# A change to a kernel

A Trainium2 kernel in raw Bass. Each change is traced through the code before it is run; then its result is given, and at the end why.

## The inputs

From the reference program:

~~~python
kernel_name = 'mk_adaln_attn_ffn_d1_seqx_r8_ba4d8b'
~~~

The reference program's inputs, by name, type and shape:

~~~text
x: float32 [8, 128, 512]
itok_B_0_23: int32 [8]
itok_B_4_50: int32 [8]
L0_cond_W: float32 [512, 512]
L0_cond_b: float32 [512]
L0_cond_lora_As: float32 [32, 512, 16]
L0_cond_lora_Bs: float32 [32, 16, 512]
L0_attn_scales_q: float32 [4, 4096]
L0_attn_scales_k: float32 [4, 1024]
L0_attn_scales_v: float32 [4, 1024]
L0_attn_scales_o: float32 [32, 512]
L0_attn_qw_q: int32 [512, 4096]
L0_attn_qw_k: int32 [512, 1024]
L0_attn_qw_v: int32 [512, 1024]
L0_attn_qw_o: int32 [4096, 512]
L0_cond2_A: float32 [64, 512, 16]
L0_cond2_B: float32 [64, 16, 512]
L0_ffn_gamma: float32 [512]
L0_ffn_beta: float32 [512]
L0_ffn_w1: float32 [512, 512]
L0_ffn_b1: float32 [512]
L0_ffn_w3: float32 [512, 512]
L0_ffn_b3: float32 [512]
~~~

## The kernel

This version passes the check below. Parts that the changes do not touch are left out, as marked.

~~~python
import concourse.bass as bass
from concourse import mybir
from contextlib import ExitStack
import numpy as np
# ... lines 5 to 10 stand in the diff
AX = mybir.AxisListType
P = 128
B = 8
D = 512
T = B * P
C = D // P
NH, NKV = 32, 8
REP = NH // NKV
R = 16
HALF = T // 2
HB = B // 2
ZERO = 8.0
# ... lines 23 to 28 stand in the diff
K_ID, K_COS, K_SIN, K_TRI, K_ONE, K_BLK = 0, P, 2 * P, 3 * P, 4 * P, 5 * P
K_MAG, K_PAR, K_END = K_BLK + B, K_BLK + B + 1, K_BLK + B + 3
def shape_constants():
    t = np.zeros((P, K_END), np.float32)
    t[:, K_ID:K_ID + P] = np.eye(P, dtype=np.float32)
    inv = (np.float32(1.0) / np.power(np.float32(10000.0), np.arange(0, P, 2, dtype=np.float32) / np.float32(P)))
    ang = (np.arange(P, dtype=np.float32)[None, :] * inv.astype(np.float32)[:, None]).astype(np.float32)
    t[:, K_COS:K_COS + P] = np.concatenate([np.cos(ang), np.cos(ang)], 0)
    t[:, K_SIN:K_SIN + P] = np.concatenate([-np.sin(ang), np.sin(ang)], 0)
# ... lines 38 to 44 stand in the diff
          low_a, low_b, gamma, beta, w1, b1, w3, b3, out):
    const_dram = nc.inline_tensor(shape_constants(), name="shape_constants").ap()
    ctx = ExitStack()
    with ctx:
        ctx.enter_context(nc.allow_non_contiguous_dma(reason="a bias of 512 values, one per partition"))
        def sb(name, shape, dt=F32):
            return ctx.enter_context(nc.sbuf_tensor(name, shape, dt))
        def sem(name):
            return ctx.enter_context(nc.semaphore(name))
        consts = sb("consts", [P, K_END])
        ident, ones = consts[:, K_ID:K_ID + P], consts[:, K_ONE:K_ONE + P]
        cos, sin = consts[:, K_COS:K_COS + P], consts[:, K_SIN:K_SIN + P]
        low_mask = consts[:, K_BLK:K_BLK + B]
# ... lines 58 to 63 stand in the diff
        h_hi = sb("h_hi", [P, C, T], F32R)
        h_lo = sb("h_lo", [P, C, T], F32R)
        ctx_hi = sb("ctx_hi", [P, 2, T], F32R)
        ctx_lo = sb("ctx_lo", [P, 2, T], F32R)
        wkv_i = sb("wkv_i", [P, 2, C, P], I32)
        wkv = sb("wkv", [P, 2, C, P], F32R)
        wq_i = sb("wq_i", [P, C, REP * P], I32)
        wq = sb("wq", [P, 2, C, P], F32R)
        wo_i = sb("wo_i", [P, 2, D], I32)
        wo = sb("wo", [P, 2, D], F32R)
        stage = sb("stage", [P, 4, HALF])
# ... lines 75 to 84 left out
        probs = sb("probs", [P, 2, 2, HALF])
# ... lines 86 to 98 left out
        rows = sb("rows", [P, 3, D])
        w_q = sb("w_q", [P, 4, D], BF16)
        y_qT = sb("y_qT", [P, 2, 2, C, P], BF16)
# ... lines 102 to 104 left out
        low_gT = sb("low_gT", [P, D])
# ... lines 106 to 114 left out
        nA = qT[:, 1, 0:C * P].rearrange("p (c n) -> p c n", c=C)
        nB = qT[:, 1, C * P:C * P + D]
        uT = kT[:, :]
        w_nat = [probs[:, i, j, :] for i in range(2) for j in range(2)] + [swap_q[:, 0, :], swap_q[:, 1, :], swap_k[:, 0, :], swap_k[:, 1, :]]
        w_rounded = [w_q[:, k, :] for k in range(4)] + [y_qT[:, m, k, :, :].rearrange("p c n -> p (c n)") for m in range(2) for k in range(2)]
        diag = probsT[:, :, :]
        sc_nat = rope_c[:, 0, :]
        so_nat = rope_c[0:NH, 1, :]
        low_h = kT[:, 0:2 * P]
        q_flat = qT[:, :, :].rearrange("p a (b i) -> p (a b) i", i=D)
# ... lines 125 to 131 stand in the diff
        var = sb("var", [P, B])
        std = sb("std", [P, B])
        rstd = sb("rstd", [P, 3, B])
        y_max = sb("y_max", [P, 2, B])
        y_scale = sb("y_scale", [P, 2, B])
        y_inv = sb("y_inv", [P, 2, B])
        pair = [ctx.enter_context(nc.psum_tensor(f"pair{n}", [P, 2, HALF], F32)) for n in range(3)]
        flow = [ctx.enter_context(nc.psum_tensor(f"flow{n}", [P, HALF], F32)) for n in range(2)]
        banks = [pair[n // 2][:, n % 2, :] for n in range(6)] + [flow[0][:, :], flow[1][:, :]]
        d_const, d_la, d_na, d_bias = sem("d_const"), sem("d_la"), sem("d_na"), sem("d_bias")
# ... lines 142 to 148 left out
        d_out = [sem("d_out0"), sem("d_out1")]
# ... lines 150 to 168 left out
        scores_done, negmax_done = sem("scores_done"), sem("negmax_done")
        exp_done, inv_done, probs_done = sem("exp_done"), sem("inv_done"), sem("probs_done")
        probsT_done, probsT_kept = sem("probsT_done"), sem("probsT_kept")
        pv_done, ctx_kept, ctx_split = sem("pv_done"), sem("ctx_kept"), sem("ctx_split")
        so_set, mask_made, table_set = sem("so_set"), sem("mask_made"), sem("table_set")
        lowh_done, lowh_kept, low_done = sem("lowh_done"), sem("lowh_kept"), sem("low_done")
        low_summed, low_mean, low_centred, low_scaled = sem("low_summed"), sem("low_mean"), sem("low_centred"), sem("low_scaled")
        squares_done = sem("squares_done")
        var_done, std_done, ln_done = sem("var_done"), sem("std_done"), sem("ln_done")
        scaled_done, b3_added = sem("scaled_done"), sem("b3_added")
# ... lines 179 to 191 stand in the diff
                  [(Q, 0), (O, 1), (Q, 1), (Q, 2), (Q, 3), (K, 2), (O, 2), (O, 3), (K, 3), (O, 0)],
                  [(Q, 0), (O, 1), (Q, 1), (Q, 2), (Q, 3), (V, 0), (V, 1), (O, 2), (O, 3), (V, 2), (O, 0)],
                  [(Q, 0), (O, 1), (Q, 1), (Q, 2), (Q, 3), (V, 3), (O, 2), (O, 3), (O, 0)]]
        STEPS = [(h, s) for h in range(REP) for s in PERIOD[h]]
        SKIPPED = 3
        def present(h, s, first, last):
            if first and h == 0 and s[0] == O and s[1] > 0:
                return False
            return not (last and (s[0] in (K, V) or s[0] == Q and h >= 2))
        def by_act(s):
# ... lines 202 to 229 left out
            if first:
                return None
            return [(t[0] - REP, t[1]) for t in STEPS if pair_of(*t) == pair_of(h, s, last)][-1]
        STEPS_LOOP = steps_by(NKV - 1, REP - 1, (O, 0), False, True)
        DRAINS_LOOP = drains_by(NKV - 1, REP - 1, (O, 0), False, True)
        Q_PAIRS = [pair[0], pair[1], pair[2], pair[0]]
        V_PAIRS = [pair[1], pair[2], pair[0], pair[1]]
        TAIL_PAIR = {1: 0, 2: 2, 3: 1}
        STRIP = 2 * R
        STRIPS = [slice(STRIP * q, STRIP * q + STRIP) for q in range(HB)]
# ... lines 240 to 251 stand in the diff
            body(0, True, False)
            with eng.Fori(1, NKV - 1) as g:
                body(g, False, False)
            body(NKV - 1, False, True)
        def wait(eng, s, n):
            if not isinstance(n, int) or n > 0:
                eng.wait_ge(s, n)
        half = [slice(0, HALF), slice(HALF, T)]
        def linear_bank(k):
            return banks[k]
# ... lines 262 to 269 left out
        def seq(b):
            return slice(b * P, (b + 1) * P)
# ... lines 272 to 277 left out
        def _(sp):
# ... lines 279 to 324 left out
            for m, row in enumerate((gamma, beta, b1)):
                sp.dma_start(rows[:, m, :], row.partition_broadcast(P)).then_inc(d_rows, 16)
# ... lines 327 to 352 left out
            for b in range(B):
                if b < LATE_OUT:
                    sp.wait_ge(out_made, b + 1)
                else:
                    sp.wait_ge(out_late, b - LATE_OUT + 1)
                sp.dma_start(out[b, :, :], y_out[:, b % 2, :]).then_inc(d_out[b % 2], 16)
            for s in d_out:
                sp.wait_ge(s, 16 * (B // 2))
        @block.gpsimd
        def _(pool):
            for c in range(C):
                pool.dma_start(W_nat[c], W[seq(c), :]).then_inc(d_w[c], 16)
# ... lines 365 to 369 left out
            pool.dma_start(bias_col[:, :], bias.rearrange("(c p) -> p c", p=P)).then_inc(d_bias, 16)
# ... lines 371 to 377 left out
            def early_part(table, source, into, f, done):
                pool.tensor_tensor(per_seq(into[:, f, :]), per_seq(source), on_each_seq(table), ALU.mult).then_inc(done, 1)
            def early_add(count, f, target, parts, done):
                pool.wait_ge(early_cos, count)
                pool.wait_ge(early_sin, count)
                pool.tensor_tensor(target[:, half[f]], parts[0][:, f, :], parts[1][:, f, :], ALU.add).then_inc(done, 1)
# ... lines 384 to 398 left out
            def body(g, first, last):
                for h in range(REP):
                    n = REP * g + h
                    ahead = not (last and h == 3)
                    def q_part(table, source, into, ready, done, f):
                        pool.wait_ge(*ready)
                        wait(pool, q_roped, 2 * n + f + 1)
                        pool.tensor_tensor(per_seq(into[:, f, :]), per_seq(source[:, f, :]), on_each_seq(table), ALU.mult).then_inc(done, 1)
# ... lines 407 to 411 left out
                    def q_add(f):
                        pool.wait_ge(q_cos, 2 * n + f + 1)
                        pool.wait_ge(q_sin, 2 * n + f + 1)
                        pool.tensor_tensor(qT[:, (h + 1) % 2, half[f]], rope_c[:, f, :], rope_s[:, f, :], ALU.add).then_inc(q_roped, 1)
                    def k_cosine(f):
                        pool.wait_ge(swapped_k, 32 * g + 32)
                        pool.tensor_tensor(per_seq(raw_k[:, f, :]), per_seq(raw_k[:, f, :]), on_each_seq(cos), ALU.mult).then_inc(k_cos, 1)
                    def k_sine(f):
                        pool.wait_ge(swapped_k, 32 * g + 32)
                        pool.tensor_tensor(per_seq(swap_k[:, f, :]), per_seq(swap_k[:, f, :]), on_each_seq(sin), ALU.mult).then_inc(k_sin, 1)
                    def k_add(f):
# ... lines 423 to 425 left out
                        pool.tensor_tensor(kT[:, half[f]], raw_k[:, f, :], swap_k[:, f, :], ALU.add).then_inc(k_roped, 1)
                    def normalise(f):
                        pool.wait_ge(inv_done, 2 * n + f + 1)
                        pr = per_seq(probs[:, 0, f, :])
                        pool.tensor_tensor(pr, pr, rowinv[:, f, :].unsqueeze(2).broadcast_to([P, HB, P]), ALU.mult).then_inc(probs_done, 1)
# ... lines 431 to 452 left out
                            k_add(1)
                    if ahead:
                        if not (first and h == 0):
                            pool.wait_ge(dve_drained, drains_by(g, h, (O, 3), first, last))
                        pool.tensor_copy(so_now[:, (h + 1) % 2:(h + 1) % 2 + 1, :], so_cols[:, bass.ds(n + 1, 1), :]).then_inc(so_set, 1)
                    if not (last and h >= 1):
                        copy_scale((h + 1) % 2, n + 3, q_scale_set)
                    if h == 0 and not last:
                        copy_scale(3, NH + NKV + 1 + g, v_scale_set)
            over_groups(pool, body)
# ... lines 463 to 480 stand in the diff
            def load_x(f):
                for b in range(HB * f, HB * f + HB):
                    act.dma_start(x_nat[b], x[b, :, :]).then_inc(d_x[b], 16)
            load_x(0)
            act.dma_start(consts[:, P:K_END], const_dram[:, P:K_END]).then_inc(d_tables, 16)
            load_x(1)
            def load_ff(k):
                act.dma_start(w_nat[k], (w1, w3)[k // C][seq(k % C), :]).then_inc(d_ff[k], 16)
            for k in range(C):
                load_ff(k)
            act.wait_ge(d_const, 16)
            act.activation(std[:, 0:1], ident[:, 0:1], ACT.Exp).then_inc(table_set, 1)
            def keep_x(b, bank):
                act.wait_ge(xT_done, b + 1)
                act.activation(accT[:, :, seq(b)], bank.rearrange("p (c n) -> p c n", c=C), ACT.Copy).then_inc(xT_act, 1)
            for c in range(0, C, 2):
                keep_x(c, banks[c])
                act.wait_ge(WT_done, c + 1)
                act.activation(WT[:, :, seq(c)], banks[4 + c].rearrange("p (c n) -> p c n", c=C), ACT.Copy).then_inc(WT_act, 1)
            def keep_weights(k):
                m, oc = k // C, k % C
                act.wait_ge(ffT_done, k // 2 + 1)
                act.activation(ffT[:, m, :, oc * P:(oc + 2) * P].rearrange("p c (k n) -> p c k n", k=2),
                               banks[7 - k // 2 % 2].bitcast(BF16).rearrange("p (k c n) -> p c k n", k=2, c=C),
                               ACT.Copy).then_inc(ffT_kept, 1)
            def keep_upper(k):
                f, c = k // C, k % C
                act.wait_ge(lin_done, k + 1)
                act.activation(h_hi[:, c, half[f]], linear_bank(k), ACT.Identity, bias=bias_col[:, c:c + 1]).then_inc(hi_made, 1)
# ... lines 510 to 520 left out
            def dequant(dst, src, made):
                act.activation(dst, src, ACT.Copy, bias=-ZERO).then_inc(made, 1)
# ... lines 523 to 529 left out
            def early(kind, u, f, n=0):
                act.wait_ge(early_proj, 4 * u + 1)
                act.activation(early_home(kind, f), banks[0], ACT.Copy,
                               scale=sc_now[:, scale_slot(kind, n), 0:1]).then_inc(early_first, 1)
            def early_wide(kind, u, into, n=0):
                act.wait_ge(early_proj, 4 * u + 1)
                act.activation(flat(raw(kind)[:, :, :]), flat(into[:, :, :]), ACT.Copy,
                               scale=sc_now[:, scale_slot(kind, n), 0:1]).then_inc(early_first, 1)
            def exps(n, f, bank):
                act.wait_ge(negmax_done, 2 * n + f + 1)
                for b in range(HB):
                    e = act.activation(probs[:, 0, f, seq(b)], bank[:, seq(b)], ACT.Exp,
                                       bias=negmax[:, f, b:b + 1], accum_out=rowsum[:, f, b:b + 1])
# ... lines 543 to 554 left out
            for m in range(2):
                act.wait_ge(ffrow_done, m + 1)
                act.activation(ff_row[:, m, :], banks[4 + m], ACT.Copy).then_inc(ffrow_kept, 1)
# ... lines 558 to 562 left out
            act.activation(low_bT[:, :, :], banks[7].rearrange("p (c n) -> p c n", c=C), ACT.Copy).then_inc(lowT_kept, 1)
            act.wait_ge(lowT_done, 2)
            act.activation(low_aT[:, :], banks[4], ACT.Copy).then_inc(lowT_kept, 1)
# ... lines 566 to 571 left out
            for f in range(2):
                act.wait_ge(vT_done, f + 1)
                act.activation(v_now[:, HB * f:HB * f + HB, :], per_seq(banks[4 + f]), ACT.Copy).then_inc(v_kept, 1)
            def body(g, first, last):
                for h in range(REP):
                    n = REP * g + h
                    def drain_first(kind, n):
                        act.wait_ge(step_done, steps_by(g, h, (kind, 0), first, last))
                        act.activation(flat(raw(kind)[:, :, :]), flat(pair[pair_of(h, (kind, 0), last)][:, :, :]), ACT.Copy,
                                       scale=sc_now[:, scale_slot(kind, h), 0:1]).then_inc(act_drained, 1)
                    def keep_turned(f):
                        act.wait_ge(probsT_done, 2 * n + f + 1)
                        act.activation(probsT[:, f, :], flow[f][:, :], ACT.Copy).then_inc(probsT_kept, 1)
                    def keep_values(turned, f):
                        act.wait_ge(vT_done, 2 * turned + f + 1)
                        act.activation(v_now[:, HB * f:HB * f + HB, :], per_seq(flow[f][:, :]), ACT.Copy).then_inc(v_kept, 1)
                    def keep_upper_context(f):
                        act.wait_ge(pv_done, 2 * n + f + 1)
                        act.activation(ctx_hi[:, h % 2, half[f]], flow[f][:, :], ACT.Copy).then_inc(ctx_kept, 1)
# ... lines 591 to 626 left out
            act.activation(low_sum[:, 1:2], low_sum[:, 0:1], ACT.Copy, scale=-1.0 / D).then_inc(low_mean, 1)
            act.wait_ge(low_mean, 1)
            act.activation(low_aT[:, :], low_aT[:, :], ACT.Identity, bias=low_sum[:, 1:2]).then_inc(low_centred, 1)
            act.activation(std[:, 0:1], ident[:, 0:1], ACT.Sqrt).then_inc(table_set, 1)
            act.wait_ge(d_rows, 64)
            for c in range(C):
                act.wait_ge(lowh_done, HB * (c + 1))
                act.activation(accT[:, c, :], accT[:, c, :], ACT.Identity, bias=b3_col[:, c:c + 1]).then_inc(b3_added, 1)
            for k in range(HB, B):
                act.wait_ge(low_done, k + 1)
                act.activation((rope_c, rope_s)[k % 2][:, k // 2 % 2, :], banks[LOW_ORDER[k]], ACT.Square, accum_out=squares[:, k - HB:k - HB + 1]).then_inc(squares_done, 1)
            act.wait_ge(var_done, 1)
            act.activation(std[:, :], var[:, :], ACT.Sqrt).then_inc(std_done, 1)
# ... lines 640 to 689 stand in the diff
            def link(ins):
                own[0] += 1
                ins.then_inc(dve_own, 1)
                dve.wait_ge(dve_own, own[0])
            dve.wait_ge(d_const, 16)
            dve.tensor_copy(ident_b[:, :], ident).then_inc(consts_made, 1)
            def quantise_weights(k):
                m, c = k // C, k % C
                src, scale, inv = w_nat[k], ff_scale[:, m, c:c + 1], ff_inv[:, m, c:c + 1]
                dve.wait_ge(d_ff[k], 16)
                link(dve.tensor_reduce(inv, src, AX.X, ALU.max, apply_absolute_value=True))
                link(dve.tensor_scalar(scale, inv, 1.0 / QMAX, TINY, ALU.mult, ALU.max))
                link(dve.reciprocal(inv, scale))
                link(dve.tensor_scalar(src, src, inv, MAGIC, ALU.mult, ALU.add))
                link(dve.tensor_scalar(src, src, MAGIC + QMAX, MAGIC - QMAX, ALU.min, ALU.max))
                dve.tensor_scalar(w_rounded[k], src, MAGIC, None, ALU.subtract).then_inc(ffq_made, 1)
                dve.tensor_scalar(diag[:, m, seq(c)], ident, scale, None, ALU.mult).then_inc(diag_made, 1)
            def keep_x(b, bank):
                dve.wait_ge(xT_done, b + 1)
                dve.tensor_copy(accT[:, :, seq(b)], bank.rearrange("p (c n) -> p c n", c=C)).then_inc(xT_dve, 1)
            for c in range(1, C, 2):
                keep_x(c, banks[c])
                dve.wait_ge(WT_done, c + 1)
                dve.tensor_copy(WT[:, :, seq(c)], banks[4 + c].rearrange("p (c n) -> p c n", c=C)).then_inc(WT_dve, 1)
            def keep_scales():
                dve.wait_ge(scT_done, 1)
                dve.tensor_scalar(sc_cols[:, 0:NH, :], banks[6][:, 0:P].rearrange("p (g h) -> p h g", g=C), SCALE, None, ALU.mult).then_inc(scT_kept, 1)
# ... lines 717 to 722 left out
            def keep_lora_rows(f):
                dve.wait_ge(u_done, f + 1)
                dve.tensor_tensor(per_seq(uT[:, half[f]]), per_seq(banks[4 + f]),
                                  lora_mask[:, HB * f:HB * f + HB].unsqueeze(2).broadcast_to([P, HB, P]),
                                  ALU.mult).then_inc(u_kept, 1)
            def keep_rest(k):
                f, c = k // C, k % C
                dve.wait_ge(hi_made, k + 1)
                dve.scalar_tensor_tensor(out=h_lo[:, c, half[f]], in0=linear_bank(k), scalar=bias_col[:, c:c + 1],
                                         in1=h_hi[:, c, half[f]], op0=ALU.add, op1=ALU.subtract).then_inc(lo_made, 1)
            dve.wait_ge(d_tables, 16)
            dve.tensor_scalar(lora_mask[:, :], low_mask, 2.0, None, ALU.mult).then_inc(mask_made, 1)
# ... lines 735 to 751 left out
            def early_groups(kind, u, f, n=0):
                into = early_home(kind, f)
                dve.wait_ge(early_first, u + 1)
                for j in range(1, C):
# ... lines 756 to 758 left out
                    dve.scalar_tensor_tensor(out=into, in0=banks[j], scalar=sc_now[:, scale_slot(kind, n), j:j + 1], in1=into,
                                             op0=ALU.mult, op1=ALU.add).then_inc(early_added, 1)
            def early_wide(kind, u, pairs, n=0):
                into = flat(raw(kind)[:, :, :])
                dve.wait_ge(early_first, u + 1)
                for j in range(1, C):
# ... lines 765 to 767 left out
                    dve.scalar_tensor_tensor(out=into, in0=flat(pairs[j][:, :, :]), scalar=sc_now[:, scale_slot(kind, n), j:j + 1],
                                             in1=into, op0=ALU.mult, op1=ALU.add).then_inc(early_added, 1)
            def maxima(n, f, last_head=False):
                dve.wait_ge(scores_done, 2 * n + f + 1)
                dve.tensor_reduce(negmax[:, f, :], per_seq(score_bank(f, last_head)), AX.X, ALU.max, negate=True).then_inc(negmax_done, 1)
# ... lines 773 to 785 left out
            def body(g, first, last):
                for h in range(REP):
# ... lines 788 to 791 left out
                    def drain(kind, j):
# ... lines 793 to 801 left out
                        dve.scalar_tensor_tensor(out=into, in0=flat(pair[pair_of(h, (kind, j), last)][:, :, :]),
                                                 scalar=sc_now[:, scale_slot(kind, h), j:j + 1], in1=into,
                                                 op0=ALU.mult, op1=ALU.add).then_inc(dve_drained, 1)
                    def add_output(c):
# ... lines 806 to 812 left out
                        a = accT[:, c, :]
                        dve.scalar_tensor_tensor(out=a, in0=flat(pair[pair_of(h, (O, c), last)][:, :, :]),
                                                 scalar=so_now[:, (h if c == 0 else h - 1) % 2, c:c + 1],
                                                 in1=a, op0=ALU.mult, op1=ALU.add).then_inc(dve_drained, 1)
# ... lines 817 to 843 left out
                    if last and h == 0:
                        dve.tensor_reduce(low_sum[:, 0:1], low_aT[:, :], AX.X, ALU.add).then_inc(low_summed, 1)
# ... lines 846 to 855 left out
            for i, c in enumerate(range(1, C)):
                dve.wait_ge(step_done, STEPS_LOOP + i + 1)
                dve.wait_ge(dve_drained, drains_by(NKV - 1, REP - 1, (O, c), False, True))
                a = accT[:, c, :]
                dve.scalar_tensor_tensor(out=a, in0=flat(pair[TAIL_PAIR[c]][:, :, :]), scalar=so_now[:, (NH - 1) % 2, c:c + 1],
                                         in1=a, op0=ALU.mult, op1=ALU.add).then_inc(dve_drained, 1)
            dve.wait_ge(lowh_done, HB * C)
            dve.tensor_tensor(low_h.rearrange("p (j n) -> p j n", j=2), flow[0][:, 0:2 * P].rearrange("p (j n) -> p j n", j=2),
                              parity.unsqueeze(2).broadcast_to([P, 2, P]), ALU.mult).then_inc(lowh_kept, 1)
            evens = [LOW_ORDER[k] for k in range(HB)]
            for k, b in enumerate(evens):
                dve.wait_ge(low_done, k + 1)
# ... lines 868 to 873 stand in the diff
                    link(ins)
            by_parity = var[:, :].rearrange("p (q j) -> p j q", j=2)
            dve.tensor_scalar(by_parity[:, 0, :], moments[:, :, 1].rearrange("p (q j) -> p j q", j=2)[:, 0, :], EPS, None, ALU.add)
            dve.wait_ge(squares_done, HB)
            link(dve.tensor_scalar(by_parity[:, 1, :], squares[:, :], 1.0 / D, EPS, ALU.mult, ALU.add))
            dve.tensor_scalar(rstd[:, 2, :], var[:, :], 0.5, None, ALU.mult).then_inc(var_done, 1)
            dve.wait_ge(std_done, 1)
            link(dve.reciprocal(rstd[:, 0, :], std[:, :]))
            link(dve.tensor_tensor(rstd[:, 1, :], rstd[:, 0, :], rstd[:, 0, :], ALU.mult))
            link(dve.tensor_tensor(rstd[:, 1, :], rstd[:, 1, :], rstd[:, 2, :], ALU.mult))
# ... lines 884 to 937 stand in the diff
            def turn_x(b, bank):
                pe.wait_ge(d_x[b], 16)
                for c in range(C):
                    mm = pe.transpose(bank[:, seq(c)], x_nat[b][:, seq(c)], ident)
                mm.then_inc(xT_done, 1)
            def lora_rows(f):
                for c in range(C):
                    mm = pe.matmul(banks[4 + f], lA[:, c, :], accT[:, c, half[f]], start=(c == 0), stop=(c == C - 1))
                mm.then_inc(u_done, 1)
            for o in range(C):
                turn_x(o, banks[o])
                pe.wait_ge(d_w[o], 16)
                for c in range(C):
                    mm = pe.transpose(banks[4 + o][:, seq(c)], W_nat[o][:, seq(c)], ident)
                mm.then_inc(WT_done, 1)
            def turn_scales():
                pe.wait_ge(xT_act, 4)
                pe.wait_ge(d_sc, 64)
                pe.transpose(banks[6][:, 0:P], sc_nat[:, 0:P], ident)
                for j in range(2):
                    a = P + C * NKV * j
                    pe.transpose(banks[6][:, a:a + C * NKV], sc_nat[0:C * NKV, (1 + j) * P:(2 + j) * P],
                                 ident[0:C * NKV, 0:C * NKV])
                for c in range(C):
                    a = P + 2 * C * NKV + NH * c
                    mm = pe.transpose(banks[6][:, a:a + NH], so_nat[:, seq(c)], ident[0:NH, 0:NH])
                mm.then_inc(scT_done, 1)
            def turn_weights(k):
# ... lines 966 to 969 left out
                for i in range(2):
                    for c in range(C):
                        mm = pe.transpose(bank[:, (i * C + c) * P:(i * C + c + 1) * P], w_rounded[k + i][:, seq(c)], ident_b[:, :])
                mm.then_inc(ffT_done, 1)
            def linear(k):
                f, o = k // C, k % C
                for c in range(C):
                    pe.matmul(linear_bank(k), WT[:, c, seq(o)], accT[:, c, half[f]], start=(c == 0), stop=False)
            def linear_lora(k):
                f, o = k // C, k % C
                pe.wait_ge(u_kept, f + 1)
                pe.matmul(linear_bank(k), lB[:, seq(o)], uT[:, half[f]], start=False, stop=True).then_inc(lin_done, 1)
# ... lines 982 to 1014 left out
            def scores(f, par, bank):
                pe.matmul(bank, ident_b[:, :], on_each_seq(tri_b[:, :]), start=True, stop=False)
                for b in range(HB):
                    t = seq(HB * f + b)
                    mm = pe.matmul(bank[:, seq(b)], qT[:, par, t], kT[:, t], start=False, stop=(b == HB - 1))
                mm.then_inc(scores_done, 1)
            def turn_values(f, bank):
                for b in range(HB):
                    mm = pe.transpose(bank[:, seq(b)], raw_v[:, f, seq(b)], ident)
                mm.then_inc(vT_done, 1)
            def double_step(into, w, upper, lower):
                for f in range(2):
                    pe.matmul(into[:, f, :], w, upper[:, half[f]], start=True, stop=False)
                    mm = pe.matmul(into[:, f, :], w, lower[:, half[f]], start=False, stop=True)
                mm.then_inc(step_done, 1)
            def early_wide(kind, j, into):
                w = wkv[:, 1, j, :] if kind == V else wq[:, 1, j, :]
                for f in range(2):
                    pe.matmul(into[:, f, :], w, h_hi[:, j, half[f]], start=True, stop=False)
                    mm = pe.matmul(into[:, f, :], w, h_lo[:, j, half[f]], start=False, stop=True)
                mm.then_inc(early_proj, 1)
# ... lines 1036 to 1060 left out
            for c in range(C):
                mm = pe.transpose(banks[7][:, seq(c)], nB[:, seq(c)], ident)
            mm.then_inc(lowT_done, 1)
            pe.wait_ge(ffrow_kept, 2)
            for c in range(C):
                mm = pe.transpose(banks[4][:, seq(c)], nA[:, c, :], ident)
            mm.then_inc(lowT_done, 1)
# ... lines 1068 to 1089 left out
            def body(g, first, last):
                for h in range(REP):
# ... lines 1092 to 1110 left out
                    def output(c):
# ... lines 1112 to 1118 left out
                        double_step(pair[pair_of(h, (O, c), last)], wo[:, slot, seq(c)], ctx_hi[:, slot, :], ctx_lo[:, slot, :])
                    def turn_probs(f):
# ... lines 1121 to 1123 left out
                        for b in range(HB):
                            mm = pe.transpose(flow[f][:, seq(b)], probs[:, 0, f, seq(b)], ident)
                        mm.then_inc(probsT_done, 1)
                    def context(f):
# ... lines 1128 to 1130 left out
                        for b in range(HB):
                            mm = pe.matmul(flow[f][:, seq(b)], v_now[:, HB * f + b, :], probsT[:, f, seq(b)],
                                           start=(b == 0), stop=(b == HB - 1), skip_group_check=True)
                        mm.then_inc(pv_done, 1)
# ... lines 1135 to 1198 left out
            for c in range(1, C):
# ... lines 1200 to 1202 left out
                double_step(pair[TAIL_PAIR[c]], wo[:, slot, seq(c)], ctx_hi[:, slot, :], ctx_lo[:, slot, :])
            for c in range(C):
                pe.wait_ge(dve_drained, DRAINS_LOOP + c)
                for q in range(HB):
                    mm = pe.matmul(flow[0][STRIPS[q], 0:2 * P], low_bT[:, c, STRIPS[q]], accT[:, c, two_seqs(q)],
                                   start=(c == 0), stop=(c == C - 1), skip_group_check=True)
                    mm.then_inc(lowh_done, 1)
            pe.wait_ge(lowh_kept, 1)
            pe.wait_ge(low_centred, 1)
            for b in LOW_ORDER:
                pe.matmul(banks[b], low_h[STRIPS[b // 2], seq(b % 2)], low_aT[STRIPS[b // 2], :],
                          start=True, stop=True).then_inc(low_done, 1)
# ... lines 1215 to 1267 stand in the diff
        'L0_ffn_beta', 'L0_ffn_w1', 'L0_ffn_b1', 'L0_ffn_w3', 'L0_ffn_b3']
def kernel(**inputs):
    import concourse.bacc as bacc
    from concourse.bass_utils import run_bass_kernel_spmd
    nc = bacc.Bacc("TRN2", target_bir_lowering=False, num_devices=1)
    arrays, args = {}, []
    for name in _INS:
        a = np.ascontiguousarray(inputs[name])
        arrays[f"in_{name}"] = a
        args.append(nc.dram_tensor(f"in_{name}", a.shape, mybir.dt.from_np(a.dtype), kind="ExternalInput").ap())
# ... lines 1278 to 1281 left out
~~~

## The check

Each version is built for the chip and then run in the instruction-level simulator with its race detector on. The run must end, and the outputs must be finite and agree with the reference within bounds. A version can fail by a data race, a semaphore race, a deadlock, NaN or inf, wrong values, a read of memory that it has not written, or a refusal by the build. The simulator fills memory that was never written with NaN and refuses most reads of bytes that still belong to an earlier tile. The race detector takes semaphore waits and drains, with what follows from them, as order. Queue order serves between TensorE's matmuls and transposes, except in the row-tile case below; on another engine it does not order a compute instruction's write after an earlier compute instruction's read, whatever the distance. It also counts as data races, when nothing orders them, two engines on one PSUM bank and 32-partition quadrant, reads included; two matmuls from different row tiles of one tiling mode into one bank and quadrant; and two Pool instructions in which different Q7 cores both read or both write the same 16 partitions, the cores being counted from each operand's start partition. A wait on an engine's compute instruction covers its earlier compute instructions. Most reads of SBUF or PSUM bytes last written under another tensor's name are refused, padding included.

## Change 1, to the kernel above

~~~diff
--- before.py
+++ after.py
@@ -5,6 +5,7 @@
 F32 = mybir.dt.float32
 F32R = mybir.dt.float32r
 BF16 = mybir.dt.bfloat16
+F16 = mybir.dt.float16
 I32 = mybir.dt.int32
 ALU = mybir.AluOpType
 ACT = mybir.ActivationFunctionType
@@ -23,6 +24,8 @@
 SCALE = float(1.0 / np.sqrt(np.float32(P)))
 MASKED = -3.0e38
 MAGIC = 12582912.0
+HALF_ZERO = 1536.0
+HALF_MAGIC = MAGIC + 26112.0
 QMAX = 127.0
 EPS = 1e-5
 TINY = 1e-8
@@ -38,7 +41,7 @@
     t[:, K_TRI:K_TRI + P] = np.where(np.arange(P)[:, None] >= np.arange(P)[None, :], 0.0, MASKED)
     t[:, K_ONE:K_ONE + P] = 1.0
     t[:, K_BLK:K_BLK + B] = np.arange(P)[:, None] // R == np.arange(B)[None, :]
-    t[:, K_MAG] = MAGIC
+    t[:, K_MAG] = HALF_MAGIC
     t[:, K_PAR:K_PAR + 2] = np.arange(P)[:, None] // R % 2 == np.arange(2)[None, :]
     return t
 def build(nc, x, ids_a, ids_b, W, bias, lora_a, lora_b, sc_q, sc_k, sc_v, sc_o, qw_q, qw_k, qw_v, qw_o,
@@ -58,6 +61,7 @@
         magic = consts[:, K_MAG:K_MAG + 1]
         parity = consts[:, K_PAR:K_PAR + 2]
         ident_b = sb("ident_b", [P, P], BF16)
+        ident_h = sb("ident_h", [P, P], F16)
         tri_b = sb("tri_b", [P, P], BF16)
         lora_mask = sb("lora_mask", [P, B])
         accT = sb("accT", [P, C, T])
@@ -125,7 +129,6 @@
         y_ln = eight
         resid = [q_flat[:, b, :] for b in range(4)] + [WT[:, b, :] for b in range(4)]
         y_tmp, y_h, y_g, y_out = (raw_q, raw_k), rope_c, rope_s, probsT
-        y_q = w_q[:, :, :].rearrange("p (m s) n -> p m s n", m=2)
         ids = sb("ids", [1, 2, B], I32)
         stats = sb("stats", [P, B, 6])
         moments = sb("moments", [P, B, 2])
@@ -179,13 +182,12 @@
         resT_done, res_kept = sem("resT_done"), sem("res_kept")
         top_found = [sem("y1_top_found"), sem("y2_top_found")]
         rounded = [sem("y1_rounded"), sem("y2_rounded")]
-        clipped = [sem("y1_clipped"), sem("y2_clipped")]
-        yq_made = [sem("y1q_made"), sem("y2q_made")]
         yT_done = [sem("y1T_done"), sem("y2T_done")]
         yT_kept = [sem("y1T_kept"), sem("y2T_kept")]
         ff_done = [sem("ff1_done"), sem("ff2_done")]
         ff_scaled = [sem("ff1_scaled"), sem("ff2_scaled")]
-        b1_added, b1_late, gelu_done = sem("b1_added"), sem("b1_late"), sem("gelu_done")
+        b1_added, gelu_done = sem("b1_added"), sem("gelu_done")
+        stats_done, half_made = sem("stats_done"), sem("half_made")
         out_made, out_late = sem("out_made"), sem("out_late")
         Q, K, V, O = "q", "k", "v", "o"
         PERIOD = [[(Q, 0), (O, 1), (Q, 1), (Q, 2), (Q, 3), (K, 0), (O, 2), (O, 3), (K, 1), (O, 0)],
@@ -240,12 +242,14 @@
         LOW_ORDER = [2 * q + j for j in range(2) for q in range(HB)]
         def two_seqs(q):
             return slice(2 * q * P, (2 * q + 2) * P)
-        SCALED, RESID = banks[0], [banks[7], banks[1], banks[6]]
-        LATE_B1, LATE_OUT = B - 2, B - 3
-        def turned_rows(m, b):
-            return banks[2 + b % 2][:, m * C * P // 2:(m + 1) * C * P // 2].bitcast(BF16)
+        SCALED, RESID = [banks[0], banks[2]], banks[4]
+        LATE_OUT = 4
+        def turned_rows(m):
+            return banks[1 + 2 * m][:, 0:C * P // 2].bitcast(F16)
         def layer_bank(m, b):
-            return banks[((4, 5), (1, 6))[m][b % 2]]
+            return banks[((5, 5), (6, 7))[m][b % 2]]
+        def rounded_rows(m, b):
+            return y_tmp[m][:, b % 2, :].bitcast(F16).rearrange("p (n h) -> p n h", h=2)[:, :, 0]
         def score_bank(f, last_head):
             return pair[2][:, f, :] if last_head else flow[f][:, :]
         def over_groups(eng, body):
@@ -463,18 +467,28 @@
             pool.wait_ge(d_rows, 64)
             pool.wait_ge(low_centred, 1)
             pool.tensor_tensor(low_gT[:, :], low_aT[:, :], rows[:, 0, :], ALU.mult).then_inc(low_scaled, 1)
-            for i in range(2, LATE_OUT + 5):
-                if i < LATE_B1 + 2:
-                    b = i - 2
-                    pool.wait_ge(ff_scaled[0], b + 1)
-                    pool.tensor_tensor(y_h[:, b % 2, :], y_h[:, b % 2, :], rows[:, 2, :], ALU.add).then_inc(b1_added, 1)
-                if i >= 5:
-                    b = i - 5
-                    pool.wait_ge(res_kept, b + 1)
-                    pool.wait_ge(ff_scaled[1], b + 1)
-                    if b >= 2:
-                        pool.wait_ge(d_out[b % 2], 16 * (b // 2))
-                    pool.tensor_tensor(y_out[:, b % 2, :], probs[:, 0, b % 2, :], resid[b], ALU.add).then_inc(out_made, 1)
+            pool.tensor_copy(ident_h[:, :], ident).then_inc(half_made, 1)
+            def add_bias(b):
+                pool.wait_ge(ff_scaled[0], b + 1)
+                pool.tensor_tensor(y_h[:, b % 2, :], y_h[:, b % 2, :], rows[:, 2, :], ALU.add).then_inc(b1_added, 1)
+            def add_residual(b):
+                pool.wait_ge(ff_scaled[1], b + 1)
+                pool.wait_ge(res_kept, b + 1)
+                if b >= 2:
+                    pool.wait_ge(d_out[b % 2], 16 * (b // 2))
+                pool.tensor_tensor(y_out[:, b % 2, :], probs[:, 0, b % 2, :], resid[b], ALU.add).then_inc(out_made, 1)
+            add_bias(0)
+            add_bias(1)
+            add_bias(2)
+            add_bias(3)
+            add_bias(4)
+            add_bias(5)
+            add_residual(0)
+            add_bias(6)
+            add_residual(1)
+            add_bias(7)
+            add_residual(2)
+            add_residual(3)
         @block.scalar
         def _(act):
             act.dma_start(consts[:, 0:P], const_dram[:, 0:P]).then_inc(d_const, 16)
@@ -640,50 +654,69 @@
             act.activation(y_inv[:, 1, 0:1], ident[:, 0:1], ACT.Gelu).then_inc(table_set, 1)
             def keep_residual(b):
                 act.wait_ge(resT_done, b + 1)
-                act.activation(resid[b], RESID[b % 3], ACT.Copy).then_inc(res_kept, 1)
+                act.activation(resid[b], RESID, ACT.Copy).then_inc(res_kept, 1)
             def keep_yT(m, b):
                 act.wait_ge(yT_done[m], b + 1)
-                act.activation(y_qT[:, m, b % 2, :, :],
-                               turned_rows(m, b).rearrange("p (c n) -> p c n", c=C),
-                               ACT.Copy).then_inc(yT_kept[m], 1)
-            def round_rows(m, b, src):
+                act.activation(y_qT[:, m, b % 2, :, :], turned_rows(m).rearrange("p (c n) -> p c n", c=C),
+                               ACT.Copy, bias=-HALF_ZERO).then_inc(yT_kept[m], 1)
+            def round_rows(m, b):
                 act.wait_ge(top_found[m], b + 1)
-                if b >= 2:
-                    act.wait_ge(yq_made[m], b - 1)
+                src = y_g[:, b % 2, :] if m else y_ln[b]
                 act.activation(y_tmp[m][:, b % 2, :], src, ACT.Identity, bias=magic,
                                scale=y_inv[:, m, b:b + 1]).then_inc(rounded[m], 1)
-            def take_magic(m, b):
-                act.wait_ge(clipped[m], b + 1)
+            def gelu_rows(b):
+                act.wait_ge(b1_added, b + 1)
                 if b >= 2:
-                    act.wait_ge(yT_done[m], b - 1)
-                act.activation(y_q[:, m, b % 2, :], y_tmp[m][:, b % 2, :], ACT.Copy, bias=-MAGIC).then_inc(yq_made[m], 1)
-            def gelu_rows(b):
-                if b < LATE_B1:
-                    act.wait_ge(b1_added, b + 1)
-                else:
-                    act.wait_ge(b1_late, b - LATE_B1 + 1)
-                if b >= 2:
-                    act.wait_ge(top_found[1], b - 1)
                     act.wait_ge(rounded[1], b - 1)
                 act.activation(y_g[:, b % 2, :], y_h[:, b % 2, :], ACT.Gelu).then_inc(gelu_done, 1)
-            for i in range(B + 3):
-                if i < B:
-                    round_rows(0, i, y_ln[i])
-                if i < 3:
-                    for b in range(3 * i, min(3 * i + 3, B)):
-                        keep_residual(b)
-                if 2 <= i < B + 2:
-                    gelu_rows(i - 2)
-                if i >= 3:
-                    round_rows(1, i - 3, y_g[:, (i - 3) % 2, :])
-                if i < B:
-                    take_magic(0, i)
-                if i >= 3:
-                    take_magic(1, i - 3)
-                if i < B:
-                    keep_yT(0, i)
-                if i >= 3:
-                    keep_yT(1, i - 3)
+            keep_residual(0)
+            round_rows(0, 0)
+            keep_residual(1)
+            keep_yT(0, 0)
+            round_rows(0, 1)
+            keep_residual(2)
+            round_rows(0, 2)
+            keep_yT(0, 1)
+            round_rows(0, 3)
+            keep_residual(3)
+            keep_yT(0, 2)
+            gelu_rows(0)
+            round_rows(0, 4)
+            keep_yT(0, 3)
+            round_rows(0, 5)
+            gelu_rows(1)
+            keep_yT(0, 4)
+            round_rows(1, 0)
+            keep_residual(4)
+            round_rows(1, 1)
+            gelu_rows(2)
+            keep_yT(0, 5)
+            keep_yT(1, 0)
+            round_rows(0, 6)
+            gelu_rows(3)
+            keep_yT(1, 1)
+            round_rows(1, 2)
+            keep_yT(0, 6)
+            keep_residual(5)
+            round_rows(0, 7)
+            gelu_rows(4)
+            round_rows(1, 3)
+            keep_yT(0, 7)
+            keep_yT(1, 2)
+            gelu_rows(5)
+            round_rows(1, 4)
+            keep_yT(1, 3)
+            keep_residual(6)
+            gelu_rows(6)
+            round_rows(1, 5)
+            keep_yT(1, 4)
+            round_rows(1, 6)
+            gelu_rows(7)
+            keep_yT(1, 5)
+            keep_residual(7)
+            round_rows(1, 7)
+            keep_yT(1, 6)
+            keep_yT(1, 7)
         @block.vector
         def _(dve):
             own = [0]
@@ -868,6 +901,8 @@
                 ins = dve.bn_stats(stats[:, b, :], banks[b])
                 if k == HB - 1:
                     link(ins)
+                else:
+                    ins.then_inc(stats_done, 1)
             for b in evens:
                 ins = dve.bn_aggr(moments[:, b, :], stats[:, b, :])
                 if b == evens[-1]:
@@ -884,54 +919,75 @@
             link(dve.tensor_scalar(rstd[:, 1, :], rstd[:, 1, :], -1.0, 1.5, ALU.mult, ALU.add))
             link(dve.tensor_tensor(rstd[:, 0, :], rstd[:, 0, :], rstd[:, 1, :], ALU.mult))
             dve.wait_ge(d_rows, 64)
-            def find_top(m, b, src):
+            def norm(b):
+                dve.wait_ge(scaled_done, b + 1)
+                dve.scalar_tensor_tensor(out=y_ln[b], in0=SCALED[b % 2], scalar=rstd[:, 0, b:b + 1], in1=rows[:, 1, :],
+                                         op0=ALU.mult, op1=ALU.add).then_inc(ln_done, 1)
+            def find_top(m, b):
+                if m:
+                    dve.wait_ge(gelu_done, b + 1)
+                else:
+                    dve.wait_ge(ln_done, b + 1)
                 top = y_max[:, m, b:b + 1]
-                link(dve.tensor_reduce(top, src, AX.X, ALU.max, apply_absolute_value=True))
+                link(dve.tensor_reduce(top, y_g[:, b % 2, :] if m else y_ln[b], AX.X, ALU.max, apply_absolute_value=True))
                 link(dve.tensor_scalar(y_scale[:, m, b:b + 1], top, 1.0 / QMAX, TINY, ALU.mult, ALU.max))
                 dve.reciprocal(y_inv[:, m, b:b + 1], y_scale[:, m, b:b + 1]).then_inc(top_found[m], 1)
-            def clip(m, b):
-                dve.wait_ge(rounded[m], b + 1)
-                t = y_tmp[m][:, b % 2, :]
-                dve.tensor_scalar(t, t, MAGIC + QMAX, MAGIC - QMAX, ALU.min, ALU.max).then_inc(clipped[m], 1)
-            def scale_product(m, b, out):
+            def scale_product(m, b):
                 dve.wait_ge(ff_done[m], b + 1)
+                if m and 2 <= b < LATE_OUT + 2:
+                    dve.wait_ge(out_made, b - 1)
+                out = probs[:, 0, b % 2, :] if m else y_h[:, b % 2, :]
                 dve.scalar_tensor_tensor(out=out, in0=layer_bank(m, b), scalar=y_scale[:, m, b:b + 1],
                                          in1=ff_row[:, m, :], op0=ALU.mult, op1=ALU.mult).then_inc(ff_scaled[m], 1)
-            def norm(b):
-                dve.wait_ge(scaled_done, b + 1)
-                dve.scalar_tensor_tensor(out=y_ln[b], in0=SCALED, scalar=rstd[:, 0, b:b + 1], in1=rows[:, 1, :],
-                                         op0=ALU.mult, op1=ALU.add).then_inc(ln_done, 1)
-                dve.wait_ge(ln_done, b + 1)
-                find_top(0, b, y_ln[b])
+            def add_residual(b):
+                dve.wait_ge(ff_scaled[1], b + 1)
+                dve.wait_ge(res_kept, b + 1)
+                dve.wait_ge(d_out[b % 2], 16 * (b // 2))
+                dve.tensor_tensor(y_out[:, b % 2, :], probs[:, 0, b % 2, :], resid[b], ALU.add).then_inc(out_late, 1)
             norm(0)
-            for i in range(B + 5):
-                if 2 <= i < B + 2:
-                    b = i - 2
-                    if b >= 2:
-                        dve.wait_ge(gelu_done, b - 1)
-                    scale_product(0, b, y_h[:, b % 2, :])
-                    if b >= LATE_B1:
-                        dve.wait_ge(ff_scaled[0], b + 1)
-                        dve.tensor_tensor(y_h[:, b % 2, :], y_h[:, b % 2, :], rows[:, 2, :], ALU.add).then_inc(b1_late, 1)
-                if i >= 5:
-                    b = i - 5
-                    if 2 <= b < LATE_OUT + 2:
-                        dve.wait_ge(out_made, b - 1)
-                    scale_product(1, b, probs[:, 0, b % 2, :])
-                    if b >= LATE_OUT:
-                        dve.wait_ge(ff_scaled[1], b + 1)
-                        dve.wait_ge(res_kept, b + 1)
-                        dve.wait_ge(d_out[b % 2], 16 * (b // 2))
-                        dve.tensor_tensor(y_out[:, b % 2, :], probs[:, 0, b % 2, :], resid[b], ALU.add).then_inc(out_late, 1)
-                if 3 <= i < B + 3:
-                    dve.wait_ge(gelu_done, i - 2)
-                    find_top(1, i - 3, y_g[:, (i - 3) % 2, :])
-                if i + 1 < B:
-                    norm(i + 1)
-                if i < B:
-                    clip(0, i)
-                if 3 <= i < B + 3:
-                    clip(1, i - 3)
+            find_top(0, 0)
+            norm(1)
+            norm(2)
+            find_top(0, 1)
+            norm(3)
+            find_top(0, 2)
+            norm(4)
+            find_top(0, 3)
+            scale_product(0, 0)
+            norm(5)
+            find_top(0, 4)
+            scale_product(0, 1)
+            find_top(0, 5)
+            find_top(1, 0)
+            scale_product(0, 2)
+            find_top(1, 1)
+            norm(6)
+            scale_product(0, 3)
+            find_top(0, 6)
+            find_top(1, 2)
+            norm(7)
+            scale_product(0, 4)
+            find_top(0, 7)
+            find_top(1, 3)
+            scale_product(0, 5)
+            scale_product(1, 0)
+            find_top(1, 4)
+            scale_product(0, 6)
+            scale_product(1, 1)
+            find_top(1, 5)
+            scale_product(0, 7)
+            find_top(1, 6)
+            scale_product(1, 2)
+            scale_product(1, 3)
+            find_top(1, 7)
+            scale_product(1, 4)
+            add_residual(4)
+            scale_product(1, 5)
+            add_residual(5)
+            scale_product(1, 6)
+            add_residual(6)
+            scale_product(1, 7)
+            add_residual(7)
         @block.tensor
         def _(pe):
             pe.wait_ge(d_const, 16)
@@ -1215,53 +1271,87 @@
             def scaled_product(b):
                 if b == 0:
                     pe.wait_ge(low_scaled, 1)
-                    pe.wait_ge(var_done, 1)
+                if b < 2:
+                    pe.wait_ge(stats_done, b + 1)
                 else:
-                    pe.wait_ge(ln_done, b)
-                pe.matmul(SCALED, low_h[STRIPS[b // 2], seq(b % 2)], low_gT[STRIPS[b // 2], :], start=True, stop=True).then_inc(scaled_done, 1)
+                    pe.wait_ge(ln_done, b - 1)
+                pe.matmul(SCALED[b % 2], low_h[STRIPS[b // 2], seq(b % 2)], low_gT[STRIPS[b // 2], :], start=True, stop=True).then_inc(scaled_done, 1)
             def turn_residual(b):
                 if b == 0:
                     pe.wait_ge(b3_added, C)
-                if b >= 3:
-                    pe.wait_ge(res_kept, b - 2)
+                    pe.wait_ge(stats_done, 3)
+                else:
+                    pe.wait_ge(res_kept, b)
                 for c in range(C):
-                    mm = pe.transpose(RESID[b % 3][:, seq(c)], accT[:, c, seq(b)], ident)
+                    mm = pe.transpose(RESID[:, seq(c)], accT[:, c, seq(b)], ident)
                 mm.then_inc(resT_done, 1)
             def turn_rows(m, b):
-                pe.wait_ge(yq_made[m], b + 1)
-                if b >= 2:
-                    pe.wait_ge(yT_kept[m], b - 1)
+                if m == 0 and b == 0:
+                    pe.wait_ge(half_made, 1)
+                pe.wait_ge(rounded[m], b + 1)
+                if b >= 1:
+                    pe.wait_ge(yT_kept[m], b)
                 for c in range(C):
-                    mm = pe.transpose(turned_rows(m, b)[:, seq(c)], y_q[:, m, b % 2, seq(c)], ident_b[:, :])
+                    mm = pe.transpose(turned_rows(m)[:, seq(c)], rounded_rows(m, b)[:, seq(c)], ident_h[:, :])
                 mm.then_inc(yT_done[m], 1)
             def layer(m, b):
                 pe.wait_ge(yT_kept[m], b + 1)
-                if b >= 2:
-                    pe.wait_ge(ff_scaled[m], b - 1)
+                if m == 0 and b >= 1:
+                    pe.wait_ge(ff_scaled[0], b)
+                if m == 1 and b >= 2:
+                    pe.wait_ge(ff_scaled[1], b - 1)
                 for c in range(C):
                     mm = pe.matmul(layer_bank(m, b), y_qT[:, m, b % 2, c, :], ffT[:, m, c, :],
                                    start=(c == 0), stop=(c == C - 1))
                 mm.then_inc(ff_done[m], 1)
             scaled_product(0)
-            for b in range(3):
-                turn_residual(b)
+            turn_residual(0)
             scaled_product(1)
-            for i in range(B + 3):
-                if i + 2 < B:
-                    scaled_product(i + 2)
-                if i < 2:
-                    for b in range(3 * i + 3, min(3 * i + 6, B)):
-                        turn_residual(b)
-                if i < B:
-                    turn_rows(0, i)
-                if i >= 3:
-                    turn_rows(1, i - 3)
-                if i < B:
-                    layer(0, i)
-                if i == 3:
-                    pe.wait_ge(res_kept, B)
-                if i >= 3:
-                    layer(1, i - 3)
+            scaled_product(2)
+            turn_residual(1)
+            scaled_product(3)
+            turn_rows(0, 0)
+            scaled_product(4)
+            turn_residual(2)
+            layer(0, 0)
+            turn_rows(0, 1)
+            scaled_product(5)
+            turn_residual(3)
+            turn_rows(0, 2)
+            layer(0, 1)
+            scaled_product(6)
+            turn_rows(0, 3)
+            scaled_product(7)
+            layer(0, 2)
+            turn_rows(0, 4)
+            turn_residual(4)
+            layer(0, 3)
+            turn_rows(1, 0)
+            turn_rows(0, 5)
+            turn_residual(5)
+            layer(0, 4)
+            turn_rows(1, 1)
+            layer(1, 0)
+            turn_rows(0, 6)
+            layer(0, 5)
+            layer(1, 1)
+            turn_rows(1, 2)
+            turn_rows(0, 7)
+            layer(0, 6)
+            turn_residual(6)
+            turn_rows(1, 3)
+            layer(0, 7)
+            layer(1, 2)
+            turn_rows(1, 4)
+            layer(1, 3)
+            turn_rows(1, 5)
+            turn_residual(7)
+            layer(1, 4)
+            turn_rows(1, 6)
+            layer(1, 5)
+            turn_rows(1, 7)
+            layer(1, 6)
+            layer(1, 7)
 _INS = ['x', 'itok_B_0_23', 'itok_B_4_50', 'L0_cond_W', 'L0_cond_b', 'L0_cond_lora_As', 'L0_cond_lora_Bs',
         'L0_attn_scales_q', 'L0_attn_scales_k', 'L0_attn_scales_v', 'L0_attn_scales_o', 'L0_attn_qw_q',
         'L0_attn_qw_k', 'L0_attn_qw_v', 'L0_attn_qw_o', 'L0_cond2_A', 'L0_cond2_B', 'L0_ffn_gamma',
~~~

### Trace

1. Hunks in order.
- Constants: `F16`, `HALF_ZERO`, `HALF_MAGIC`; column `K_MAG` of the table becomes `HALF_MAGIC`.
- New SBUF `ident_h` [128,128] F16, 256 bytes per partition; `y_q` is removed.
- Semaphores: `clipped`, `yq_made`, `b1_late` go (five); `stats_done`, `half_made` come (two).
- Banks: `SCALED` 0/2, `RESID` 4, `turned_rows` 1 and 3, layer 0 on 5, layer 1 on 6/7; `LATE_OUT` is 4; `rounded_rows` is new.
- Pool: `ident_h` copy, explicit `add_bias`/`add_residual` order.
- ACT: `take_magic` gone, `keep_yT` has a bias, explicit order.
- DVE: `stats_done` increments, `clip` gone, explicit order.
- PE: new waits, F16 transposes, explicit order.

2. Arithmetic. MAGIC is 1.5·2^23, bits 0x4B400000, spacing 1. Adding 26112 = 0x6600 gives 0x4B406600, and a rounded q moves the low half to 0x6600+q, between 0x6581 and 0x667F. As fp16, 0x6600 is 1.5·1024 = 1536 with spacing 1, so the low half reads 1536+q. `rounded_rows` takes `h=0` of each pair, the low half in little-endian order. `bias=-HALF_ZERO` then leaves q, exact in bf16. Without the clip, |y|·inv is at most 127 times about 1+1e-6, which rounds to 127. Values hold.

3. Legality of the F16 transposes. Output is 256 fp32 words viewed as 512 fp16, written in 128-element unit-step runs. The Trainium skill says a 2-byte transpose writes pairs as words and is right where runs are even and start on 4 bytes; 256-byte offsets satisfy that. Input, identity and output are all F16. ACT may read PSUM in any dtype.

4. `ident_h`: is it written before use? Pool writes it and increments `half_made`; `turn_rows(0,0)` waits `half_made` 1. Its source `ident` arrives by `d_const`; Pool has waited `low_centred`, from ACT, which earlier waited `d_const`. Closed. The space total cannot be formed; growth is 256 bytes.

5. First writes into banks after the low product. DVE's `bn_stats` goes over 0, 2, 4, 6, with `stats_done` on the first three. `scaled_product(0)` writes bank 0 after 1, `scaled_product(1)` bank 2 after 2, `turn_residual(0)` bank 4 after 3. Bank 2 had row tile 1 (b=2) and now gets row tile 0: `bn_stats` waited `low_done` 2, so that matmul is complete. Banks 1, 3, 5, 7 were read by ACT's Square; the `rounded` and `yT_kept` waits cover earlier ACT work. Bank 6's `bn_stats` precedes `top_found[1]`, from which `yT_kept[1]` follows.

6. Reuse of banks. `scaled_product(2)` waits `ln_done` 1, norm(0) on bank 0; b=7 waits 6, norm(5) on bank 2. This also orders different row tiles. `turn_residual(b)` waits `res_kept` b. `turn_rows(m,b)` waits `yT_kept[m]` b. `layer(0,b)` waits `ff_scaled[0]` b on the single bank 5; `layer(1,b)` waits b-1 on two. No bank has two purposes in this phase, so losing `res_kept, B` leaves no hole.

7. `y_tmp`: `round_rows(m,b)` overwrites what `turn_rows(m,b-2)` read, with no explicit wait on it. ACT must have run `keep_yT(m,b-2)`, which waits `yT_done[m]` b-1, before. In the list: keep(0,0) before round(0,2), keep(0,1) before (0,3), (0,2) before (0,4), (0,3) before (0,5), (0,4) before (0,6), (0,5) before (0,7). For m=1: (1,0) before (1,2), (1,1) before (1,3), (1,2) before (1,4), (1,3) before (1,5), (1,4) immediately before (1,6), (1,5) before (1,7). All hold.

8. `y_qT`: `keep_yT(m,b)` overwrites what `layer(m,b-2)` reads. Its `yT_done` wait covers PE work before `turn_rows(m,b)`. Layer (0,0) precedes turn (0,2); (0,4) precedes (0,6); (0,5) precedes (0,7); (1,0) precedes (1,2); (1,1) precedes (1,3); (1,5) precedes (1,7). The other pairs also stand in order.

9. `y_h`: does `scale_product(0,b)`, having lost its `gelu_done` wait, race with `gelu_rows(b-2)`? `find_top(1,b-2)` supplies `gelu_done` b-1. DVE's list has F(1,0) before S(0,2), F(1,1) before S(0,3), F(1,2) before S(0,4), F(1,3) before S(0,5), F(1,4) before S(0,6), F(1,5) before S(0,7). `y_g`: gelu(b) waits `rounded[1]` b-1, and that round itself waited `top_found[1]` b-1, covering both readers.

10. `probs` and `y_out`. S(1,2)..S(1,5) wait `out_made` 1..4, the Pool reads. S(1,6) overwrites the slot DVE's `add_residual(4)` read: `add_residual(5)` waits `ff_scaled[1]` 6, incremented by S(1,5), which follows that read, so the wait covers it. `add_residual(6)` does likewise for S(1,7). `y_out` waits `d_out` at 16·(b//2): 32 for b=4, 48 for b=7. SP switches to `out_late` at b=4, matching Pool's four.

11. `resid`: `keep_residual(0)` now precedes `round_rows(0,0)`. Its `resT_done` wait follows PE's scores and transposes, and PE's `low_scaled` and `stats_done` waits, so earlier qT users are covered. What `eight` aliases is left out; every y_ln slot keeps its b.

12. Deadlock, run by hand. PE sc0, tr0, sc1; DVE N0, F00, N1; ACT K0, r00. PE then runs sc2, tr1, sc3, turn00; DVE N2 releases sc4; K1 releases tr2. L00 follows y00; turn01, sc5 (`ln_done` 4), tr3, turn02 after y01. DVE N4, F03, S00, N5, F04, S01 after L01, F05; ACT K3, y02, g0 release F10. Middle: S02 needs L02 (done), then L03; g1 releases F11; r10, r11, g2 release F12; turn10, turn05, tr5 (K4), L04 release S04. g3 releases F13; L05 releases S05; L10 releases S10; r12, y06, K5, r07, g4 release F14.

13. Last trips: L06 needs y06 and S05; S06, S11; g5 releases F15; tr6, turn13, L07 release S07. Pool's bias 6 waits behind residual 0, which has S10 and `res_kept` 1; g6 releases F16. S12 and S13 need `out_made` 1, 2, available. Bias 7 follows residual 1, g7 releases F17. tr7 has K6; K7 follows. Residuals 2 and 3 need only S12, S13 and the output DMAs. Nothing cycles.

14. Forecast: no fault is expected. The riskiest access is `round_rows(m,b)` over the strided F16 source of `turn_rows(m,b-2)`, closed by `act.wait_ge(yT_done[m], b + 1)` in the earlier `keep_yT`. Residual doubt lies in omitted lines and the builder's treatment of the F16 view.

Verdict before the run: it passes the check (chance of passing: 87 in 100).

### Result

The version passed the check. It also gave the right result on a Trainium2 chip.

## Why change 1 passed

A near version failed with a data race:

~~~text
PsumBankConflict: PSUM bank conflict (core 0): PE WRITE(pair0) and the earlier Activation READ(pair0) both use PSUM bank 1, partitions 0-31, and nothing orders them: the earlier instruction is Activation instruction #602 and engine PE is only synchronized with Activation instructions through #601.
Prior Instruction I-1697 : ACT Activation wait:S[y1T_done]>=5 out=[dt.bfloat16@y_qT_set:[[2048, 128], [1, 512]]] in=[dt.float16@pair0_set+1024:[[2048, 128], [1, 512]], -1536, 1, 0] func=ActivationFunctionType.Copy  update:S[y1T_kept]++1
[cut]
~~~

From that version to this one (the hunks that bear on the fault; 7 others are left out):

~~~diff
--- before.py
+++ after.py
@@ -244,7 +244,7 @@
             return slice(2 * q * P, (2 * q + 2) * P)
         SCALED, RESID = [banks[0], banks[2]], banks[4]
-        LATE_OUT = 5
-        def turned_rows(m, b):
-            return banks[1 + 2 * (b % 2)][:, m * C * P // 2:(m + 1) * C * P // 2].bitcast(F16)
+        LATE_OUT = 4
+        def turned_rows(m):
+            return banks[1 + 2 * m][:, 0:C * P // 2].bitcast(F16)
         def layer_bank(m, b):
             return banks[((5, 5), (6, 7))[m][b % 2]]
@@ -680,13 +679,13 @@
             keep_yT(0, 1)
             round_rows(0, 3)
+            keep_residual(3)
             keep_yT(0, 2)
-            keep_residual(3)
+            gelu_rows(0)
             round_rows(0, 4)
-            gelu_rows(0)
             keep_yT(0, 3)
             round_rows(0, 5)
             gelu_rows(1)
+            keep_yT(0, 4)
             round_rows(1, 0)
-            keep_yT(0, 4)
             keep_residual(4)
             round_rows(1, 1)
@@ -1290,6 +1290,8 @@
                     pe.wait_ge(half_made, 1)
                 pe.wait_ge(rounded[m], b + 1)
+                if b >= 1:
+                    pe.wait_ge(yT_kept[m], b)
                 for c in range(C):
-                    mm = pe.transpose(turned_rows(m, b)[:, seq(c)], rounded_rows(m, b)[:, seq(c)], ident_h[:, :])
+                    mm = pe.transpose(turned_rows(m)[:, seq(c)], rounded_rows(m, b)[:, seq(c)], ident_h[:, :])
                 mm.then_inc(yT_done[m], 1)
             def layer(m, b):
~~~

PSUM bank 1 could have broken most easily. The near version used `banks[1 + 2 * (b % 2)]` for both layers, split by column halves, and `turn_rows`, apart from `half_made` in its first call, waited only on `rounded[m]`. Its message names the Activation read: `y1T_done` >= 5, so `keep_yT(0, 4)`, on bank 1 (`pair0_set+1024`). It does not name the PE instruction. The likely one is `turn_rows(1, 0)`, writing the other half of that bank after waiting `rounded[1]` >= 1. In that version ACT issued `round_rows(1, 0)` just before `keep_yT(0, 4)`, which fits "only synchronized with Activation instructions through #601" against read #602. Separate columns do not help: the Trainium skill's PSUM page counts a collision per bank and 32-partition quadrant, and the message applies that rule.

Here `return banks[1 + 2 * m][:, 0:C * P // 2].bitcast(F16)` gives layer 0 bank 1 and layer 1 bank 3. Within a layer, `pe.wait_ge(yT_kept[m], b)` makes each turn wait for the previous read. `keep_yT(0, 4)` also now stands before `round_rows(1, 0)`, so the old wait alone would cover that read.

The trace in hindsight. Step 6 decided it: `turn_rows(m,b)` waits `yT_kept[m]` b, and each bank used in the final layers has one purpose. That closes the near version's conflict, though step 14 named the `y_tmp` overwrite as riskiest.

Step 13 is false in "Residuals 2 and 3 need only S12, S13 and the output DMAs": `add_residual` also waits `res_kept` 3 and 4, long met by then, so the order stands.

The result settles step 14's doubt about the builder and the F16 view. Step 11 rested partly on the left-out definition of `eight`.

To carry over. When a change puts two streams into different columns of one PSUM bank, check that every PE write waits for the other engine's last read of that bank and quadrant; a wait on an instruction issued before that read on the reader's queue does not cover it.
